# Rework of the attention phase's two shared PSUM banks: q/k low-part split moved to the vector engine, with transposes, projections and P·V products reassigned and reordered on all engines

A Trainium2 kernel in raw Bass, reviewed for correctness before it was run.

## The reference

~~~python
import numpy as np
import jax
import jax.numpy as jnp
def _softmax(x, axis=-1):
    return jax.nn.softmax(x, axis=axis)
def _gelu(x):
    return jax.nn.gelu(x, approximate=True)
def _silu(x):
    return jax.nn.silu(x)
def _sigmoid(x):
    return jax.nn.sigmoid(x)
def _layernorm(x, axis=-1, eps=1e-05):
    m = jnp.mean(x, axis=axis, keepdims=True)
    v = jnp.var(x, axis=axis, keepdims=True)
    return (x - m) / jnp.sqrt(v + eps)
def _scatter_add(tgt, idx, src, axis=0):
    return tgt.at[idx].add(src)
def _segment_sum(src, seg, n):
    return jax.ops.segment_sum(src, seg, n)
kernel_name = 'mk_prb_d1_jaxref_r8_66ae17'
def setup_inputs(seed: int=0):
    np.random.seed(seed)
    _w = jnp.asarray
    def _L0_attn_setup():
        import jax, jax.numpy as jnp
        import numpy as np
        HIDDEN = 256
        HEADS = 16
        HEAD_DIM = HIDDEN // HEADS
        NEG = -10000000000.0
        key = jax.random.key(seed)
        k1, k2, k3 = jax.random.split(key, 3)
        x = jax.random.normal(k1, (2, 256, HIDDEN), dtype=jnp.float32)
        w_qkv = jax.random.normal(k2, (HIDDEN, 3 * HIDDEN), dtype=jnp.float32) / np.sqrt(HIDDEN)
        w_out = jax.random.normal(k3, (HIDDEN, HIDDEN), dtype=jnp.float32) / np.sqrt(HIDDEN)
        return {'x': x, 'w_qkv': w_qkv, 'w_out': w_out}
    _L0_attn_in = _L0_attn_setup()
    def _L0_ffn_setup():
        import jax, jax.numpy as jnp
        import numpy as np
        BF16 = jnp.bfloat16
        E4M3 = jnp.float8_e4m3fn
        FEATURES = 256
        HIDDEN = 1024
        B, S = (4, 256)
        def _qdot(x, w, out_dtype=BF16):
            return jnp.dot(x.astype(E4M3), w.astype(E4M3), preferred_element_type=out_dtype)
        key = jax.random.key(seed)
        k1, k2, k3 = jax.random.split(key, 3)
        x = jax.random.normal(k1, (B, S, FEATURES), dtype=BF16)
        w_gating = jax.random.normal(k2, (2, FEATURES, HIDDEN), dtype=jnp.float32) / np.sqrt(FEATURES)
        w_linear = jax.random.normal(k3, (HIDDEN, FEATURES), dtype=jnp.float32) / np.sqrt(HIDDEN)
        return {'x': x, 'w_gating': w_gating, 'w_linear': w_linear}
    _L0_ffn_in = _L0_ffn_setup()
    _d = {'L0_attn_x': _L0_attn_in['x'], 'L0_attn_w_qkv': _L0_attn_in['w_qkv'], 'L0_attn_w_out': _L0_attn_in['w_out'], 'L0_ffn_w_gating': _L0_ffn_in['w_gating'], 'L0_ffn_w_linear': _L0_ffn_in['w_linear']}
    _x0 = _d['L0_attn_x']
    _d['L0_attn_x'] = jax.random.normal(jax.random.fold_in(jax.random.key(seed), 1), (16, 256, 256), dtype=_x0.dtype)
    del _x0
    return _d
def reference(L0_attn_x, L0_attn_w_qkv, L0_attn_w_out, L0_ffn_w_gating, L0_ffn_w_linear):
    def _L0_attn_ref(x, w_qkv, w_out):
        import jax, jax.numpy as jnp
        import numpy as np
        HIDDEN = 256
        HEADS = 16
        HEAD_DIM = HIDDEN // HEADS
        NEG = -10000000000.0
        b, s, _ = x.shape
        qkv = x @ w_qkv
        qkv = qkv.reshape(b, s, 3, HEADS, HEAD_DIM)
        q, k, v = (qkv[:, :, 0], qkv[:, :, 1], qkv[:, :, 2])
        scale = jnp.sqrt(jnp.float32(HEAD_DIM)).astype(x.dtype)
        q = q / scale
        scores = jnp.einsum('bqhd,bkhd->bhqk', q, k)
        causal_mask = jnp.arange(s)[:, None] >= jnp.arange(s)[None, :]
        scores = jnp.where(causal_mask[None, None], scores, NEG)
        attn = jax.nn.softmax(scores, axis=-1)
        out = jnp.einsum('bhqk,bkhd->bqhd', attn, v).reshape(b, s, HIDDEN)
        return out @ w_out
    def _L0_ffn_ref(x, w_gating, w_linear):
        import jax, jax.numpy as jnp
        import numpy as np
        BF16 = jnp.bfloat16
        E4M3 = jnp.float8_e4m3fn
        FEATURES = 256
        HIDDEN = 1024
        B, S = (4, 256)
        def _qdot(x, w, out_dtype=BF16):
            return jnp.dot(x.astype(E4M3), w.astype(E4M3), preferred_element_type=out_dtype)
        ff_gate = _qdot(x, w_gating[0])
        gate_value = jax.nn.gelu(ff_gate)
        ff1 = _qdot(x, w_gating[1])
        activations = gate_value * ff1
        outputs = _qdot(activations, w_linear)
        return outputs
    x = L0_attn_x
    xn = _layernorm(x, axis=-1)
    x = x + _L0_attn_ref(xn, L0_attn_w_qkv, L0_attn_w_out) + _L0_ffn_ref(xn, L0_ffn_w_gating, L0_ffn_w_linear)
    return x
_drawn_inputs = setup_inputs
def setup_inputs(seed=0):
    import zlib
    import numpy as np
    out = dict(_drawn_inputs(seed))
    spreads = {}
    factors = {}
    for name, (base, spread) in spreads.items():
        noise = np.random.default_rng([zlib.crc32(name.encode()), seed]).standard_normal(out[name].shape)
        drawn = base * np.exp(spread * noise) if base else spread * noise
        out[name] = jnp.asarray(drawn.astype(out[name].dtype))
    for name, factor in factors.items():
        out[name] = (out[name] * factor).astype(out[name].dtype)
    return out
~~~

## The kernel before

This version passed the check below.

Parts that the change does not touch are left out, as marked.

~~~python
from contextlib import ExitStack
import concourse.bass as bass
from concourse import mybir
F32 = mybir.dt.float32
F32R = mybir.dt.float32r
BF16 = mybir.dt.bfloat16
FP8 = mybir.dt.float8e4
ALU = mybir.AluOpType
ACT = mybir.ActivationFunctionType
AXIS_X = mybir.AxisListType.X
P = 128
EPS = 1e-5
MASKED = -1e30
def attention_ffn(nc, x, w_qkv, w_out, w_gating, w_linear, out):
    B, S, D = x.shape
    H = 16
    DH = D // H
    HID = w_linear.shape[0]
    KD = D // P
    TILES = B * S // P
    CT = 4
    C = CT * P
    CHUNKS = TILES // CT
    J = HID // P
    QT = S // P
    HG = 4
    PAIRS = H // 2
    UNITS = 6
    GROUPS = 4
    NB = 4
    ROW = P // 2 - 1
    WARM_UP = 30
    Q_SCALE = DH ** -0.5
    QLO, QHI, KHI, KLO = range(4)
    x_tiles = x.rearrange("b (t p) d -> p (b t) d", p=P)
    out_tiles = out.rearrange("b (t p) d -> b p t d", p=P)
    xt_store = nc.dram_tensor("xt_store", (B, P, 2 * KD, S), F32, kind="Internal").ap()
    ctx = ExitStack()
    with ctx:
        def sb(name, shape, dt):
            return ctx.enter_context(nc.sbuf_tensor(name, shape, dt))
        def sem(name):
            return ctx.enter_context(nc.semaphore(name))
# ... lines 44 to 63 left out
        ident = sb("ident", [P, P], F32)
        spare = sb("spare", [2 * DH, 2, S], F32)
        pick = sb("pick", [P, 2, P], BF16)
        above = sb("above", [P, P // 2], BF16)
        xs = [sb(f"xs{i}", [P, 2, KD, S], F32R) for i in range(2)]
        qk_part = sb("qk_part", [P, 2, 4, S], F32R)
        v_aug = [sb(f"v_aug{i}", [P, QT, H, 2 * DH], F32) for i in range(3)]
        row_max = sb("row_max", [P, 2, QT, H], F32)
        neg_max = [sb(f"neg_max{i}", [PAIRS, S], F32R) for i in range(2)]
        qk_raw = w_raw[:, 1, :].rearrange("p (g a s) -> p g a s", g=2, a=2)
        y = [w_raw[:, 0, i * QT * D:(i + 1) * QT * D].rearrange("p (t d) -> p t d", t=QT) for i in range(2)]
        r_den = sb("r_den", [P, H], F32)
        o_by_q = xn[:, 0:2, :].rearrange("p t s -> p (t s)")
        ot_raw = xn[:, 2:4, :]
        o_norm = sb("o_norm", [P, S], F32)
        ot_part = xt_part[:, :, :, 0:S]
        ps = ctx.enter_context(nc.psum_tensor("ps", [P, 8, 512], F32))
        gate_ps, up_ps, xt_ps = [ps[:, i, :] for i in (0, 1)], [ps[:, i, :] for i in (2, 3)], [ps[:, i, :] for i in (4, 5)]
        exp_ps, max_ps, misc = ps[:, 0:3, :], ps[:, 3:6, :], ps[:, 6:8, :]
# ... lines 83 to 93 left out
        down_ready, ffn_done, residual_done = sem("down_ready"), sem("ffn_done"), sem("residual_done")
        xs_in = [sem(f"xs_in{i}") for i in range(2)]
        qk_ready = [sem(f"qk_ready{i}") for i in range(2)]
        qk_hi = [sem(f"qk_hi{i}") for i in range(2)]
        qk_lo = [sem(f"qk_lo{i}") for i in range(2)]
        v_ones, spare_made, stack_spare = sem("v_ones"), sem("spare_made"), sem("stack_spare")
        v_ready, v_done = sem("v_ready"), sem("v_done")
        stacked = [sem(f"stacked{i}") for i in range(2)]
        max_ready, max_done = sem("max_ready"), sem("max_done")
        qk_copied = [sem(f"qk_copied{i}") for i in range(2)]
        maxt_ready = [sem(f"maxt_ready{i}") for i in range(2)]
        neg_done = [sem(f"neg_done{i}") for i in range(2)]
        neg_in = [sem(f"neg_in{i}") for i in range(2)]
        exp_ready, exp_done = sem("exp_ready"), sem("exp_done")
        p_masked = [sem(f"p_masked{i}") for i in range(2)]
        pv_ready, o_by_q_done = sem("pv_ready"), sem("o_by_q_done")
        den_done, o_norm_done = sem("den_done"), sem("o_norm_done")
        ot_ready, ot_hi, ot_lo, ot_used = sem("ot_ready"), sem("ot_hi"), sem("ot_lo"), sem("ot_used")
        y_copied, y_done = sem("y_copied"), sem("y_done")
        y_stored = [sem(f"y_stored{i}") for i in range(2)]
        block = ctx.enter_context(nc.Block())
        def ffn_steps(step, project):
            for c in range(CHUNKS):
                step(c, c < CHUNKS - 1, c < CHUNKS - 2)
# ... lines 118 to 125 left out
        def settled(eng):
            eng.nop(nofuse=True)
        def no_projection(b):
            pass
        def has(b):
            return 0 <= b < B
        def turned(b, c):
            return 2 * b + c + 1
        def pv_bank(b, c):
            return misc[:, 1 if c == 0 or b == B - 1 else 0, :]
        @block.sync
        def _(sp):
            def load_x(c, n, done):
                sp.dma_start(xres[:, c * CT:(c + n) * CT, :], x_tiles[:, c * CT:(c + n) * CT, :]).then_inc(done, 16)
            for i in range(2):
                half = slice(i * CT // 2, (i + 1) * CT // 2)
                sp.dma_start(xres[:, half, :], x_tiles[:, half, :]).then_inc(x0_in[i], 16)
            def load_wg(i):
                half = slice(i * HID // 2, (i + 1) * HID // 2)
# ... lines 145 to 158 left out
            store_xt(0)
            sp.dma_start(w_raw[:, :, 0:3 * D], w_qkv.rearrange("(k p) n -> p k n", p=P)).then_inc(wq_in, 16)
            sp.dma_start(w_raw[:, :, 3 * D:4 * D], w_out.rearrange("(k p) n -> p k n", p=P)).then_inc(wq_in, 16)
            load_x(4, 1, x_in[3])
            for c in range(1, CHUNKS - 3):
# ... lines 164 to 180 left out
            def fill_stack(b, g):
                sp.wait_ge(qk_lo[g], b + 1)
                if b >= NB:
                    sp.wait_ge(exp_ready, 2 * (GROUPS * (b - NB) + 2 * (g + 1)))
                half = slice(4 * g, 4 * g + 4)
                for slot, parts in enumerate((slice(QHI, KLO), slice(QHI, KLO + 1, 2), slice(QLO, KLO, 2))):
                    sp.dma_start(stack[b % NB][slot:P:4, half, :, :].bitcast(F32),
                                 qk_part[:, g, parts, :].bitcast(F32)).then_inc(stacked[g], 16)
            def place_max(b, c):
                sp.wait_ge(neg_done[c], b + 1)
                sp.dma_start(stack[b % NB][ROW:P:64, 4 * c:4 * c + 4, 0, :].bitcast(F32),
                             neg_max[c][:, :].bitcast(F32)).then_inc(neg_in[c], 16)
            def store_y(b):
                sp.wait_ge(y_done, b + 1)
# ... lines 195 to 199 left out
            for g in range(2):
                fill_stack(0, g)
            store_xt(CHUNKS - 2)
            load_xs(2)
            sp.wait_ge(stack_spare, 16 * NB)
            for g in range(2):
                fill_stack(1, g)
            store_xt(CHUNKS - 1)
            for s in range(B + 3):
                if s == B:
                    place_max(s - 1, 1)
                if s >= 1 and has(s + 1):
                    fill_stack(s + 1, 0)
                    fill_stack(s + 1, 1)
                if has(s - 1) and s < B:
                    place_max(s - 1, 1)
                if has(s + 3):
                    load_xs(s + 3)
                if has(s - 3):
                    store_y(s - 3)
                if has(s):
                    place_max(s, 0)
            for i in range(2):
                sp.wait_ge(y_stored[i], 16 * (B // 2))
        @block.gpsimd
        def _(pool):
            chain = [0]
            def link(ins):
                chain[0] += 1
                ins.then_inc(const_step, 1)
                pool.wait_ge(const_step, chain[0])
            nc.gpsimd.memset(minus_half[:], -0.5)
            nc.gpsimd.memset(ident[:], 0.0)
# ... lines 233 to 236 left out
            def find_rstd(c):
                pool.wait_ge(stats_done, c + 1)
                settled(pool)
                nc.gpsimd.tensor_scalar(var_eps[:], mean_var[:, :, 1], EPS, None, ALU.add).then_inc(eps_added, 1)
                pool.wait_ge(eps_added, c + 1)
                nc.gpsimd.tensor_tensor(rstd[:], var_eps[:], minus_half[:], ALU.pow).then_inc(rstd_done, 1)
            find_rstd(0)
            find_rstd(1)
            def step(c, has_next, has_stats):
                if has_stats:
                    find_rstd(c + 2)
                for i in range(2):
                    pool.wait_ge(ffn_done, 2 * c + i + 1)
                    t = c * CT + 2 * i
                    nc.gpsimd.tensor_tensor(xres[:, bass.ds(t, 2), :], xres[:, bass.ds(t, 2), :], ffn[:, i],
                                            ALU.add).then_inc(residual_done, 1)
                if at(c, 1):
                    pool.wait_ge(wq_in, 32)
                    nc.gpsimd.tensor_scalar(w_raw[:, :, 0:D], w_raw[:, :, 0:D], Q_SCALE, None, ALU.mult).then_inc(wq_scaled, 1)
            def make_masks():
                for i in range(2):
# ... lines 258 to 261 left out
                for half in range(2):
# ... lines 263 to 265 left out
                    link(last)
                nc.gpsimd.memset(v_aug[2][:, :, :, :], 1.0).then_inc(v_ones, 1)
                link(nc.gpsimd.memset(spare[:, :, :], 0.0))
                for u in range(2):
                    for row, side, first, many, value in ((0, 0, 0, 64, MASKED), (0, 1, 64, 64, 1.0), (1, 0, P, 64, MASKED),
                                                          (1, 1, P + 64, 64, 1.0), (DH - 1, 1, 0, S, 1.0)):
                        part = spare[:, side, first:first + many]
                        last = nc.gpsimd.affine_select(part, part, pattern=[[0, many]], compare_op=ALU.not_equal, fill=value,
                                                       base=-(DH * u + row), channel_multiplier=1)
                        if u == 0 or row < DH - 1:
                            link(last)
                last.then_inc(spare_made, 1)
            make_masks()
            def split_qk(b, g):
                pool.wait_ge(qk_hi[g], b + 1)
                pool.wait_ge(qk_copied[g], b + 1)
                nc.gpsimd.tensor_tensor(qk_part[:, g, QLO:KLO + 1:3, :], qk_raw[:, g, :, :], qk_part[:, g, QHI:KLO, :].bitcast(F32),
                                        ALU.subtract).then_inc(qk_lo[g], 1)
            def first_batches(b):
                for g in range(2):
                    split_qk(b, g)
            ffn_steps(step, first_batches)
            def mask(b, c, ii):
                h = GROUPS * b + 2 * c + ii
                pool.wait_ge(exp_done, 2 * h + 1)
                width = 2 * P if ii else P
                diag = arena[:, 3 * c + 2 * ii, :, :].rearrange("p e (h q) -> p (e h) q", q=width)[:, :, 0:P]
                nc.gpsimd.affine_select(diag, diag, pattern=[[0, 1024 // width], [1, P]], compare_op=ALU.is_ge, fill=0.0,
                                        base=0, channel_multiplier=-1).then_inc(p_masked[c], 1)
                pool.wait_ge(exp_done, 2 * h + 2)
                diag = arena[:, 3 * c + 1, ii, :].rearrange("p (h q) -> p h q", q=2 * P)[:, :, 0:P]
                nc.gpsimd.affine_select(diag, diag, pattern=[[0, 2], [1, P]], compare_op=ALU.is_ge, fill=0.0,
                                        base=0, channel_multiplier=-1).then_inc(p_masked[c], 1)
            def split_ot(b, c):
                pool.wait_ge(ot_hi, 2 * b + c + 1)
                nc.gpsimd.tensor_tensor(ot_part[:, 1, c, :], ot_raw[:, c, :], ot_part[:, 0, c, :].bitcast(F32),
                                        ALU.subtract).then_inc(ot_lo, 1)
            def add_x(b):
                pool.wait_ge(y_copied, b + 1)
                nc.gpsimd.tensor_tensor(y[b % 2][:, :, :], y[b % 2][:, :, :], xres[:, b * QT:(b + 1) * QT, :], ALU.add).then_inc(y_done, 1)
            for s in range(B + 3):
                if has(s - 2):
                    mask(s - 2, 1, 1)
                if s >= 1 and has(s + 1):
                    split_qk(s + 1, 0)
                    split_qk(s + 1, 1)
                if has(s - 1):
                    mask(s - 1, 0, 0)
                    mask(s - 1, 0, 1)
                if has(s - 3):
                    add_x(s - 3)
                if has(s - 1):
                    mask(s - 1, 1, 0)
                if has(s - 2):
                    split_ot(s - 2, 0)
                    split_ot(s - 2, 1)
        @block.vector
        def _(dve):
            def tile(c, i):
                return xres[:, bass.ds(c * CT + i, 1), :].rearrange("p a d -> p (a d)")
            def find_stats(c, i):
                if at(c, 0) and i % 2 == 0:
                    dve.wait_ge(x0_in[i // 2], 16)
                elif i == 0:
                    dve.wait_ge(x_in[c - 1], 16)
                ins = nc.vector.bn_stats(stats[:, i, :], tile(c, i))
                if i == CT - 1:
                    ins.then_inc(stats_step, 1)
            def aggregate(c):
                dve.wait_ge(stats_step, c + 1)
                settled(dve)
                for i in range(CT):
                    last = nc.vector.bn_aggr(mean_var[:, i, :], stats[:, i, :])
                last.then_inc(stats_done, 1)
            def normalize(c, i):
                if i == 0:
                    dve.wait_ge(rstd_done, c + 1)
                    if not at(c, 0):
                        dve.wait_ge(xt_ready, KD * c)
                ins = nc.vector.tensor_scalar(xn[:, i, :], tile(c, i), mean_var[:, i, 0:1], rstd[:, i:i + 1],
                                              ALU.subtract, ALU.mult)
                if i == CT - 1:
                    ins.then_inc(xn_done, 1)
            def split_xt(c):
                for k in range(KD):
                    dve.wait_ge(xt_hi, KD * c + k + 1)
                    nc.vector.tensor_tensor(xt_part[:, 1, k, :], xt_ps[k][:], xt_part[:, 0, k, :].bitcast(F32),
                                            ALU.subtract).then_inc(xt_lo, 1)
            for i in range(2):
                nc.vector.memset(v_aug[i][:, :, :, :], 1.0).then_inc(v_ones, 1)
            for i in range(CT):
                find_stats(0, i)
            aggregate(0)
            for i in range(CT):
                normalize(0, i)
            dve.wait_ge(wg_in[0], 16)
            half = slice(0, HID // 2)
            nc.vector.tensor_copy(wg8[:, :, :, half], wg_raw[:, :, :, half], saturate=False).then_inc(wg_cast[0], 1)
            for i in range(CT):
                find_stats(1, i)
            dve.wait_ge(wg_in[1], 16)
            half = slice(HID // 2, HID)
            nc.vector.tensor_copy(wg8[:, 1, :, half], wg_raw[:, 1, :, half], saturate=False).then_inc(wg_cast[1], 1)
            aggregate(1)
            def split_wq(i):
                cols = slice(i * D, (i + 1) * D)
                dve.wait_ge(wq_hi_done, i + 1)
                for k in range(KD):
                    last = nc.vector.tensor_tensor(by_row(wq_part[:, 1, k, cols], i), by_head(w_raw[:, k, cols], i),
                                                   by_row(wq_part[:, 0, k, cols].bitcast(F32), i), ALU.subtract)
                last.then_inc(wq_split, 1)
            def step(c, has_next, has_stats):
                for j in range(J):
                    dve.wait_ge(gelu_done, J * c + j + 1)
                    dve.wait_ge(up_ready, J * c + j + 1)
                    settled(dve)
                    nc.vector.tensor_tensor(act8[:, j, :], up_ps[j % 2][:], gate[:, j % 2, :], ALU.mult, saturate=False).then_inc(act_done, 1)
                    if c == 0 and j == 0:
                        split_xt(0)
                    if has_next and j % 2 == 0:
                        normalize(c + 1, j // 2)
                if has_stats:
                    for i in range(CT):
                        find_stats(c + 2, i)
                if has_next:
                    split_xt(c + 1)
                if has_stats:
                    aggregate(c + 2)
                if 2 <= c <= 5:
                    split_wq(c - 2)
            ffn_steps(step, no_projection)
            def find_max(b, c, ii):
                g = GROUPS * b + 2 * c + ii
                dve.wait_ge(max_ready, 2 * g + 1)
                if c == ii == 0 and b >= 2:
                    dve.wait_ge(maxt_ready[1], b - 1)
                heads, width = (2, 2 * P) if ii else (4, P)
                to = row_max[:, b % 2, ii, PAIRS * c:PAIRS * (c + 1)].rearrange("p (u h) -> p u h", u=2)
                nc.vector.tensor_reduce(to[:, :, 4 - heads:4], max_ps[:, 0:2, :].rearrange("p e (h k) -> p e h k", k=width),
                                        axis=AXIS_X, op=ALU.max).then_inc(max_done, 1)
                dve.wait_ge(max_ready, 2 * g + 2)
                nc.vector.tensor_reduce(row_max[:, b % 2, 1, PAIRS * c + 4 * ii:PAIRS * c + 4 * ii + 2],
                                        max_ps[:, 2, :].rearrange("p (h k) -> p h k", k=2 * P),
                                        axis=AXIS_X, op=ALU.max).then_inc(max_done, 1)
            def o_to_rows(b, c):
                dve.wait_ge(pv_ready, 2 * b + c + 1)
                nc.vector.transpose(o_by_q, pv_bank(b, c)).then_inc(o_by_q_done, 1)
            def normalize_o(b, c):
                done = 2 * b + c + 1
                o = o_by_q.rearrange("p (k e) -> p k e", e=2 * DH)
                dve.wait_ge(o_by_q_done, done)
                nc.vector.reciprocal(r_den[:, :], o[:, :, DH]).then_inc(den_done, 1)
                dve.wait_ge(den_done, done)
                nc.vector.tensor_tensor(o_norm[:, :].rearrange("p (k u d) -> p u k d", u=2, d=DH),
                                        o.rearrange("p (u k) e -> p u k e", u=2)[:, :, :, 0:DH],
                                        r_den[:, :].rearrange("p (u k) -> p u k", u=2).unsqueeze(3).broadcast_to([P, 2, S // 32, DH]),
                                        ALU.mult).then_inc(o_norm_done, 1)
                dve.wait_ge(o_norm_done, done)
                if b >= 1:
                    dve.wait_ge(ot_lo, done - 2)
                nc.vector.transpose(ot_raw[:, c, :], o_norm[:, :]).then_inc(ot_ready, 1)
            for s in range(B + 2):
                if has(s - 2):
                    o_to_rows(s - 2, 0)
                if has(s):
                    find_max(s, 0, 0)
                if has(s - 2):
                    normalize_o(s - 2, 0)
                if has(s):
                    find_max(s, 0, 1)
                if has(s - 2):
                    o_to_rows(s - 2, 1)
                if has(s):
                    find_max(s, 1, 0)
                if has(s - 2):
                    normalize_o(s - 2, 1)
                if has(s):
                    find_max(s, 1, 1)
        @block.scalar
        def _(act):
            def evacuate_xt(c):
                for k in range(KD):
                    act.wait_ge(xt_ready, KD * c + k + 1)
                    settled(act)
                    nc.scalar.copy(x8[:, k, :], xt_ps[k][:], saturate=False).then_inc(x8_done, 1)
                if c >= 1:
                    act.wait_ge(xt_stored, 16 * (C // S) * c)
                for k in range(KD):
                    nc.scalar.copy(xt_part[:, 0, k, :], xt_ps[k][:]).then_inc(xt_hi, 1)
            evacuate_xt(0)
            def step(c, has_next, has_stats):
                for j in range(J):
                    act.wait_ge(gate_ready, J * c + j + 1)
                    if j >= 2:
                        act.wait_ge(act_done, J * c + j - 1)
                    nc.scalar.activation(gate[:, j % 2, :], gate_ps[j % 2][:], ACT.Gelu_apprx_tanh).then_inc(gelu_done, 1)
                    if at(c, 0) and j == 1:
                        half = slice(HID // 2, HID)
                        act.wait_ge(wg_in[1], 16)
                        nc.scalar.copy(wg8[:, 0, :, half], wg_raw[:, 0, :, half], saturate=False).then_inc(wg_cast[1], 1)
                    if at(c, 0) and j >= J // 2:
                        rows = slice(2 * j - J, 2 * j - J + 2)
                        act.wait_ge(wl_in, 16)
                        nc.scalar.copy(wl8[:, rows, :], wl_raw[:, rows, :], saturate=False).then_inc(wl_cast, 1)
                    if 2 <= c <= 5 and j == 4:
                        if c == 2:
                            act.wait_ge(wq_scaled, 1)
                        cols = slice((c - 2) * D, (c - 1) * D)
                        for k in range(KD):
# ... lines 475 to 478 left out
                for i in range(2):
                    act.wait_ge(down_ready, 2 * c + i + 1)
                    if c >= 1:
                        act.wait_ge(residual_done, 2 * c + i - 1)
                    nc.scalar.copy(ffn[:, i], down_ps[i].rearrange("p (t d) -> p t d", t=2)).then_inc(ffn_done, 1)
            def copy_qk(b, g):
                act.wait_ge(qk_ready[g], b + 1)
                if b >= 1:
                    act.wait_ge(stacked[g], 48 * b)
                made = misc[:, g, :].rearrange("p (a s) -> p a s", a=2)
                nc.scalar.copy(qk_part[:, g, QHI:KLO, :], made).then_inc(qk_hi[g], 1)
                if b >= 1:
                    act.wait_ge(qk_lo[g], b)
                nc.scalar.copy(qk_raw[:, g, :, :], made).then_inc(qk_copied[g], 1)
            def evacuate_v(b):
                act.wait_ge(v_ready, b + 1)
                if b < 3:
                    act.wait_ge(v_ones, 3)
                else:
                    act.wait_ge(pv_ready, 2 * (b - 2))
                nc.scalar.copy(v_aug[b % 3][:, :, :, 0:DH], misc[:, 1 if b else 0, :].rearrange("p (t h d) -> p t h d", t=QT, h=H)).then_inc(v_done, 1)
            def negate_max(b, c):
                act.wait_ge(maxt_ready[c], b + 1)
                if b >= 1:
                    act.wait_ge(neg_in[c], 16 * b)
                nc.scalar.mul(neg_max[c][:, :], misc[0:PAIRS, c, 0:S], -1.0).then_inc(neg_done[c], 1)
            def exponent(b, c, ii):
                h = GROUPS * b + 2 * c + ii
                act.wait_ge(exp_ready, 2 * h + 1)
                if b >= 1 and ii == 0:
                    act.wait_ge(pv_ready, 2 * (b - 1) + c + 1)
                nc.scalar.activation(arena[:, 3 * c + 2 * ii, :, :], exp_ps[:, 0:2, :], ACT.Exp).then_inc(exp_done, 1)
                act.wait_ge(exp_ready, 2 * h + 2)
                nc.scalar.activation(arena[:, 3 * c + 1, ii, :], exp_ps[:, 2, :], ACT.Exp).then_inc(exp_done, 1)
            def round_ot(b, c):
                act.wait_ge(ot_ready, 2 * b + c + 1)
                if b == 0:
                    act.wait_ge(xt_stored, 16 * B)
                else:
                    act.wait_ge(ot_used, 2 * b + c - 1)
                nc.scalar.copy(ot_part[:, 0, c, :], ot_raw[:, c, :]).then_inc(ot_hi, 1)
            def copy_y(b):
                act.wait_ge(ot_used, 2 * b + 2)
                if b >= 2:
                    act.wait_ge(y_stored[b % 2], 16 * (b // 2))
                nc.scalar.copy(y[b % 2][:, :, :], misc[:, 0, :].rearrange("p (t d) -> p t d", t=QT)).then_inc(y_copied, 1)
            def first_batches(b):
                copy_qk(b, 0)
                copy_qk(b, 1)
                if b == 0:
                    evacuate_v(0)
            ffn_steps(step, first_batches)
            for s in range(B + 3):
                if has(s - 2):
                    exponent(s - 2, 1, 1)
                if s >= 1 and has(s + 1):
                    copy_qk(s + 1, 0)
                    copy_qk(s + 1, 1)
                if s == B:
                    negate_max(s - 1, 1)
                if has(s - 1):
                    exponent(s - 1, 0, 0)
                if has(s - 1) and s < B:
                    negate_max(s - 1, 1)
                if has(s - 1):
                    exponent(s - 1, 0, 1)
                if has(s + 1):
                    evacuate_v(s + 1)
                if has(s - 3):
                    copy_y(s - 3)
                if has(s - 2):
                    round_ot(s - 2, 0)
                if has(s - 1):
                    exponent(s - 1, 1, 0)
                if has(s):
                    negate_max(s, 0)
                if has(s - 2):
                    round_ot(s - 2, 1)
        @block.tensor
        def _(pe):
            def transpose_x(c):
                pe.wait_ge(xn_done, c + 1)
                for k in range(KD):
                    if c >= 1:
                        pe.wait_ge(xt_lo, KD * (c - 1) + k + 1)
# ... lines 564 to 574 left out
            def step(c, has_next, has_stats):
# ... lines 576 to 591 left out
                        last = nc.tensor.matmul(up_ps[j % 2][:], wg8[:, 1, k, j * P:(j + 1) * P], x8[:, k, :],
                                                start=(k == 0), stop=(k == KD - 1))
                    last.then_inc(up_ready, 1)
                if has_next:
                    transpose_x(c + 1)
                if not started:
                    pe.wait_ge(wl_cast, J // 2)
                for i in range(2):
                    if c >= CHUNKS - 2:
                        pe.wait_ge(*((v_done, 1) if i == 0 and c == CHUNKS - 2 else (qk_copied[i], c - CHUNKS + 3)))
                    elif started:
                        pe.wait_ge(ffn_done, 2 * (c - 1) + i + 1)
                        settled(pe)
                    for t in range(2):
                        for j in range(J):
                            tok = (2 * i + t) * P
                            if i == t == 0 and j in (0, J - 1):
                                pe.wait_ge(act_done, J * c + (J - 1 if j == 0 else J))
                                settled(pe)
                            last = nc.tensor.matmul(down_ps[i][:, t * D:(t + 1) * D], act8[:, j, tok:tok + P], wl8[:, j, :],
                                                    start=(j == 0), stop=(j == J - 1))
                    last.then_inc(down_ready, 1)
            TERMS = [(a, z, kt) for a, z in ((0, 0), (0, 1), (1, 0)) for kt in range(KD)]
            def project_qk(b, u):
# ... lines 616 to 622 left out
                last.then_inc(qk_ready[u], 1)
            def project_v(b):
                for t in range(QT):
                    for i, (a, z, kt) in enumerate(TERMS):
                        last = nc.tensor.matmul(misc[:, 1 if b else 0, t * D:(t + 1) * D], xs[b % 2][:, z, kt, t * P:(t + 1) * P],
                                                wq_part[:, a, kt, 2 * D:3 * D], start=(i == 0), stop=(i == len(TERMS) - 1))
                last.then_inc(v_ready, 1)
            def first_batches(b):
                if b == 0:
                    pe.wait_ge(wq_split, 4)
                pe.wait_ge(ffn_done, 2 * (CHUNKS - 2 + b))
                for g in range(2):
                    project_qk(b, g)
                if b == 0:
                    pe.wait_ge(qk_copied[0], 1)
                    project_v(0)
            ffn_steps(step, first_batches)
            def put_mask(bank, rows, heads, i):
                width = 512 // heads
                first = width - P + 64 * i
                nc.tensor.matmul(max_ps[:, bank, :].rearrange("p (h k) -> p h k", k=width)[:, :, first:first + 64],
                                 pick[rows, i, :], above[rows, :].unsqueeze(1).broadcast_to([64, heads, 64]),
                                 start=(i == 0), stop=False, skip_group_check=True)
            def scores(maxima, exps):
# ... lines 647 to 704 left out
            def times_v(b, c):
                va = v_aug[b % 3]
                pe.wait_ge(p_masked[c], GROUPS * (b + 1))
                if c == 0:
                    pe.wait_ge(v_done, b + 1)
                for u in range(2):
                    for kt in range(QT):
# ... lines 712 to 715 left out
                                cols = arena[:, 3 * c, u, i * P:(i + 1) * P]
                            last = nc.tensor.matmul(pv_bank(b, c)[32 * i:32 * i + 32, u * S + kt * P:(u + 1) * S],
                                                    va[:, kt, 2 * (HG * c + i) + u, :], cols,
                                                    start=(kt == 0), stop=(kt == QT - 1), tile_position=(0, 32 * i),
                                                    skip_group_check=True)
                last.then_inc(pv_ready, 1)
            def transpose_max(b, c):
                pe.wait_ge(max_done, 2 * (GROUPS * b + 2 * (c + 1)))
                for t in range(QT):
                    last = nc.tensor.transpose(misc[0:PAIRS, c, t * P:(t + 1) * P],
                                               row_max[:, b % 2, t, PAIRS * c:PAIRS * (c + 1)], ident[:])
                last.then_inc(maxt_ready[c], 1)
            def project_out(b, c):
                pe.wait_ge(ot_lo, 2 * b + c + 1)
                for t in range(QT):
                    for i, (a, z) in enumerate(((0, 0), (0, 1), (1, 0))):
                        last = nc.tensor.matmul(misc[:, 0, t * D:(t + 1) * D], ot_part[:, z, c, t * P:(t + 1) * P],
                                                wq_part[:, a, c, 3 * D:4 * D], start=(c == t == i == 0), stop=(c == 1 and i == 2),
                                                skip_group_check=True)
                last.then_inc(ot_used, 1)
            pe.wait_ge(act_done, J * CHUNKS)
            pe.wait_ge(xt_lo, KD * CHUNKS)
            pe.wait_ge(spare_made, 1)
            for s in range(B + 3):
                if has(s) or has(s - 2):
                    scores((s, 0, 0) if has(s) else None, (s - 2, 1, 1) if has(s - 2) else None)
                if s >= 1 and has(s + 1):
                    pe.wait_ge(neg_done[0], s)
                    project_qk(s + 1, 0)
                    pe.wait_ge(*((o_by_q_done, turned(s - 2, 0)) if s >= 2 else (v_done, 2)))
                    project_qk(s + 1, 1)
                if s == B:
                    pe.wait_ge(o_by_q_done, turned(s - 2, 0))
                    transpose_max(s - 1, 1)
                if has(s) or has(s - 1):
                    scores((s, 0, 1) if has(s) else None, (s - 1, 0, 0) if has(s - 1) else None)
                if has(s - 1) and s < B:
                    pe.wait_ge(*((qk_copied[1], s + 2) if has(s + 1) else (o_by_q_done, turned(s - 2, 0))))
                    transpose_max(s - 1, 1)
                if has(s - 2) and s <= B:
                    pe.wait_ge(*((qk_copied[0], s + 2) if has(s + 1) else (neg_done[0], s)))
                    times_v(s - 2, 1)
                if has(s) or has(s - 1):
                    scores((s, 1, 0) if has(s) else None, (s - 1, 0, 1) if has(s - 1) else None)
                if has(s + 1):
                    pe.wait_ge(*((neg_done[1], s) if s >= 1 else (ffn_done, 2 * CHUNKS)))
                    project_v(s + 1)
                if has(s - 3):
                    pe.wait_ge(*((o_by_q_done, turned(s - 2, 1)) if s <= B else (y_copied, s - 3)))
                    for c in range(2):
                        project_out(s - 3, c)
                if s == B + 1:
                    pe.wait_ge(o_by_q_done, turned(s - 2, 0))
                    times_v(s - 2, 1)
                if has(s) or has(s - 1):
                    scores((s, 1, 1) if has(s) else None, (s - 1, 1, 0) if has(s - 1) else None)
                if has(s):
                    pe.wait_ge(*((y_copied, s - 2) if s >= 3 else (o_by_q_done, 2) if s == 2 else
                                 (qk_copied[0], 3) if s == 1 else (ffn_done, 2 * CHUNKS)))
                    transpose_max(s, 0)
                if has(s - 1):
                    pe.wait_ge(*((v_done, s + 2) if has(s + 1) else (neg_done[1], s)))
                    times_v(s - 1, 0)
_INS = ["L0_attn_x", "L0_attn_w_qkv", "L0_attn_w_out", "L0_ffn_w_gating", "L0_ffn_w_linear"]
_OUTS = [((16, 256, 256), "float32")]
def kernel(**inputs):
    import numpy as _np
    import concourse.bacc as _bacc
    from concourse import mybir as _mybir
    from concourse.bass_utils import run_bass_kernel_spmd as _run
    nc = _bacc.Bacc("TRN2", target_bir_lowering=False, num_devices=1)
    arrays, args = {}, []
    for name in _INS:
        a = _np.ascontiguousarray(inputs[name])
        arrays[f"in_{name}_dram"] = a
        args.append(nc.dram_tensor(f"in_{name}_dram", a.shape, _mybir.dt.from_np(a.dtype), kind="ExternalInput").ap())
    for i, (shape, dtype) in enumerate(_OUTS):
        dt = _mybir.dt.from_np(_np.dtype(dtype))
        args.append(nc.dram_tensor(f"out_{i}_dram", shape, dt, kind="ExternalOutput").ap())
# ... lines 795 to 799 left out
~~~

## The change

The q/k low part was computed on GpSimd from an SBUF copy that ScalarE made of the PSUM result. The vector engine can read PSUM itself, so `split_qk` moves there and the copy, `qk_raw` and `qk_copied` all go. The two `misc` banks are then given fixed roles: bank 0 holds q/k group 0, both P·V halves and the output projection, while bank 1 holds q/k group 1, both row-max transposes and the V projection. The max transposes come earlier in the trip, so the negated maxima reach the stack sooner, and every PE wait is rewritten for the new bank order.

~~~diff
--- before.py
+++ after.py
@@ -69,9 +69,8 @@
         qk_part = sb("qk_part", [P, 2, 4, S], F32R)
         v_aug = [sb(f"v_aug{i}", [P, QT, H, 2 * DH], F32) for i in range(3)]
         row_max = sb("row_max", [P, 2, QT, H], F32)
         neg_max = [sb(f"neg_max{i}", [PAIRS, S], F32R) for i in range(2)]
-        qk_raw = w_raw[:, 1, :].rearrange("p (g a s) -> p g a s", g=2, a=2)
         y = [w_raw[:, 0, i * QT * D:(i + 1) * QT * D].rearrange("p (t d) -> p t d", t=QT) for i in range(2)]
         r_den = sb("r_den", [P, H], F32)
         o_by_q = xn[:, 0:2, :].rearrange("p t s -> p (t s)")
         ot_raw = xn[:, 2:4, :]
@@ -99,9 +98,8 @@
         v_ones, spare_made, stack_spare = sem("v_ones"), sem("spare_made"), sem("stack_spare")
         v_ready, v_done = sem("v_ready"), sem("v_done")
         stacked = [sem(f"stacked{i}") for i in range(2)]
         max_ready, max_done = sem("max_ready"), sem("max_done")
-        qk_copied = [sem(f"qk_copied{i}") for i in range(2)]
         maxt_ready = [sem(f"maxt_ready{i}") for i in range(2)]
         neg_done = [sem(f"neg_done{i}") for i in range(2)]
         neg_in = [sem(f"neg_in{i}") for i in range(2)]
         exp_ready, exp_done = sem("exp_ready"), sem("exp_done")
@@ -131,9 +129,9 @@
             return 0 <= b < B
         def turned(b, c):
             return 2 * b + c + 1
         def pv_bank(b, c):
-            return misc[:, 1 if c == 0 or b == B - 1 else 0, :]
+            return misc[:, 1 if 2 * b + c == 2 * B - 1 else 0, :]
         @block.sync
         def _(sp):
             def load_x(c, n, done):
                 sp.dma_start(xres[:, c * CT:(c + n) * CT, :], x_tiles[:, c * CT:(c + n) * CT, :]).then_inc(done, 16)
@@ -205,21 +203,19 @@
             for g in range(2):
                 fill_stack(1, g)
             store_xt(CHUNKS - 1)
             for s in range(B + 3):
-                if s == B:
+                if has(s - 1):
                     place_max(s - 1, 1)
                 if s >= 1 and has(s + 1):
                     fill_stack(s + 1, 0)
                     fill_stack(s + 1, 1)
-                if has(s - 1) and s < B:
-                    place_max(s - 1, 1)
+                if has(s):
+                    place_max(s, 0)
                 if has(s + 3):
                     load_xs(s + 3)
                 if has(s - 3):
                     store_y(s - 3)
-                if has(s):
-                    place_max(s, 0)
             for i in range(2):
                 sp.wait_ge(y_stored[i], 16 * (B // 2))
         @block.gpsimd
         def _(pool):
@@ -275,17 +271,9 @@
                         if u == 0 or row < DH - 1:
                             link(last)
                 last.then_inc(spare_made, 1)
             make_masks()
-            def split_qk(b, g):
-                pool.wait_ge(qk_hi[g], b + 1)
-                pool.wait_ge(qk_copied[g], b + 1)
-                nc.gpsimd.tensor_tensor(qk_part[:, g, QLO:KLO + 1:3, :], qk_raw[:, g, :, :], qk_part[:, g, QHI:KLO, :].bitcast(F32),
-                                        ALU.subtract).then_inc(qk_lo[g], 1)
-            def first_batches(b):
-                for g in range(2):
-                    split_qk(b, g)
-            ffn_steps(step, first_batches)
+            ffn_steps(step, no_projection)
             def mask(b, c, ii):
                 h = GROUPS * b + 2 * c + ii
                 pool.wait_ge(exp_done, 2 * h + 1)
                 width = 2 * P if ii else P
@@ -305,11 +293,8 @@
                 nc.gpsimd.tensor_tensor(y[b % 2][:, :, :], y[b % 2][:, :, :], xres[:, b * QT:(b + 1) * QT, :], ALU.add).then_inc(y_done, 1)
             for s in range(B + 3):
                 if has(s - 2):
                     mask(s - 2, 1, 1)
-                if s >= 1 and has(s + 1):
-                    split_qk(s + 1, 0)
-                    split_qk(s + 1, 1)
                 if has(s - 1):
                     mask(s - 1, 0, 0)
                     mask(s - 1, 0, 1)
                 if has(s - 3):
@@ -392,9 +377,16 @@
                 if has_stats:
                     aggregate(c + 2)
                 if 2 <= c <= 5:
                     split_wq(c - 2)
-            ffn_steps(step, no_projection)
+            def split_qk(b, g):
+                dve.wait_ge(qk_hi[g], b + 1)
+                nc.vector.tensor_tensor(qk_part[:, g, QLO:KLO + 1:3, :], misc[:, g, :].rearrange("p (a s) -> p a s", a=2),
+                                        qk_part[:, g, QHI:KLO, :].bitcast(F32), ALU.subtract).then_inc(qk_lo[g], 1)
+            def first_batches(b):
+                for g in range(2):
+                    split_qk(b, g)
+            ffn_steps(step, first_batches)
             def find_max(b, c, ii):
                 g = GROUPS * b + 2 * c + ii
                 dve.wait_ge(max_ready, 2 * g + 1)
                 if c == ii == 0 and b >= 2:
@@ -430,8 +422,11 @@
                 if has(s):
                     find_max(s, 0, 0)
                 if has(s - 2):
                     normalize_o(s - 2, 0)
+                if s >= 1 and has(s + 1):
+                    split_qk(s + 1, 0)
+                    split_qk(s + 1, 1)
                 if has(s):
                     find_max(s, 0, 1)
                 if has(s - 2):
                     o_to_rows(s - 2, 1)
@@ -486,11 +481,8 @@
                 if b >= 1:
                     act.wait_ge(stacked[g], 48 * b)
                 made = misc[:, g, :].rearrange("p (a s) -> p a s", a=2)
                 nc.scalar.copy(qk_part[:, g, QHI:KLO, :], made).then_inc(qk_hi[g], 1)
-                if b >= 1:
-                    act.wait_ge(qk_lo[g], b)
-                nc.scalar.copy(qk_raw[:, g, :, :], made).then_inc(qk_copied[g], 1)
             def evacuate_v(b):
                 act.wait_ge(v_ready, b + 1)
                 if b < 3:
                     act.wait_ge(v_ones, 3)
@@ -500,9 +492,9 @@
             def negate_max(b, c):
                 act.wait_ge(maxt_ready[c], b + 1)
                 if b >= 1:
                     act.wait_ge(neg_in[c], 16 * b)
-                nc.scalar.mul(neg_max[c][:, :], misc[0:PAIRS, c, 0:S], -1.0).then_inc(neg_done[c], 1)
+                nc.scalar.mul(neg_max[c][:, :], misc[0:PAIRS, 1, 0:S], -1.0).then_inc(neg_done[c], 1)
             def exponent(b, c, ii):
                 h = GROUPS * b + 2 * c + ii
                 act.wait_ge(exp_ready, 2 * h + 1)
                 if b >= 1 and ii == 0:
@@ -530,29 +522,26 @@
             ffn_steps(step, first_batches)
             for s in range(B + 3):
                 if has(s - 2):
                     exponent(s - 2, 1, 1)
+                if has(s - 1):
+                    negate_max(s - 1, 1)
                 if s >= 1 and has(s + 1):
                     copy_qk(s + 1, 0)
                     copy_qk(s + 1, 1)
-                if s == B:
-                    negate_max(s - 1, 1)
                 if has(s - 1):
                     exponent(s - 1, 0, 0)
-                if has(s - 1) and s < B:
-                    negate_max(s - 1, 1)
-                if has(s - 1):
                     exponent(s - 1, 0, 1)
+                if has(s):
+                    negate_max(s, 0)
+                if has(s - 3):
+                    copy_y(s - 3)
                 if has(s + 1):
                     evacuate_v(s + 1)
-                if has(s - 3):
-                    copy_y(s - 3)
                 if has(s - 2):
                     round_ot(s - 2, 0)
                 if has(s - 1):
                     exponent(s - 1, 1, 0)
-                if has(s):
-                    negate_max(s, 0)
                 if has(s - 2):
                     round_ot(s - 2, 1)
         @block.tensor
         def _(pe):
@@ -597,9 +586,9 @@
                 if not started:
                     pe.wait_ge(wl_cast, J // 2)
                 for i in range(2):
                     if c >= CHUNKS - 2:
-                        pe.wait_ge(*((v_done, 1) if i == 0 and c == CHUNKS - 2 else (qk_copied[i], c - CHUNKS + 3)))
+                        pe.wait_ge(*((v_done, 1) if i == 0 and c == CHUNKS - 2 else (qk_lo[i], c - CHUNKS + 3)))
                     elif started:
                         pe.wait_ge(ffn_done, 2 * (c - 1) + i + 1)
                         settled(pe)
                     for t in range(2):
@@ -633,9 +622,9 @@
                 pe.wait_ge(ffn_done, 2 * (CHUNKS - 2 + b))
                 for g in range(2):
                     project_qk(b, g)
                 if b == 0:
-                    pe.wait_ge(qk_copied[0], 1)
+                    pe.wait_ge(qk_lo[0], 1)
                     project_v(0)
             ffn_steps(step, first_batches)
             def put_mask(bank, rows, heads, i):
                 width = 512 // heads
@@ -721,9 +710,9 @@
                 last.then_inc(pv_ready, 1)
             def transpose_max(b, c):
                 pe.wait_ge(max_done, 2 * (GROUPS * b + 2 * (c + 1)))
                 for t in range(QT):
-                    last = nc.tensor.transpose(misc[0:PAIRS, c, t * P:(t + 1) * P],
+                    last = nc.tensor.transpose(misc[0:PAIRS, 1, t * P:(t + 1) * P],
                                                row_max[:, b % 2, t, PAIRS * c:PAIRS * (c + 1)], ident[:])
                 last.then_inc(maxt_ready[c], 1)
             def project_out(b, c):
                 pe.wait_ge(ot_lo, 2 * b + c + 1)
@@ -738,44 +727,41 @@
             pe.wait_ge(spare_made, 1)
             for s in range(B + 3):
                 if has(s) or has(s - 2):
                     scores((s, 0, 0) if has(s) else None, (s - 2, 1, 1) if has(s - 2) else None)
+                if has(s - 1):
+                    pe.wait_ge(*((v_done, s + 1) if has(s) else (neg_done[0], s)))
+                    transpose_max(s - 1, 1)
                 if s >= 1 and has(s + 1):
-                    pe.wait_ge(neg_done[0], s)
+                    pe.wait_ge(*((o_by_q_done, turned(s - 2, 0)) if s >= 2 else (ffn_done, 2 * CHUNKS)))
                     project_qk(s + 1, 0)
-                    pe.wait_ge(*((o_by_q_done, turned(s - 2, 0)) if s >= 2 else (v_done, 2)))
+                    pe.wait_ge(neg_done[1], s)
                     project_qk(s + 1, 1)
-                if s == B:
-                    pe.wait_ge(o_by_q_done, turned(s - 2, 0))
-                    transpose_max(s - 1, 1)
                 if has(s) or has(s - 1):
                     scores((s, 0, 1) if has(s) else None, (s - 1, 0, 0) if has(s - 1) else None)
-                if has(s - 1) and s < B:
-                    pe.wait_ge(*((qk_copied[1], s + 2) if has(s + 1) else (o_by_q_done, turned(s - 2, 0))))
-                    transpose_max(s - 1, 1)
                 if has(s - 2) and s <= B:
-                    pe.wait_ge(*((qk_copied[0], s + 2) if has(s + 1) else (neg_done[0], s)))
+                    pe.wait_ge(*((qk_lo[0], s + 2) if has(s + 1) else (o_by_q_done, turned(s - 2, 0))))
                     times_v(s - 2, 1)
                 if has(s) or has(s - 1):
                     scores((s, 1, 0) if has(s) else None, (s - 1, 0, 1) if has(s - 1) else None)
-                if has(s + 1):
-                    pe.wait_ge(*((neg_done[1], s) if s >= 1 else (ffn_done, 2 * CHUNKS)))
-                    project_v(s + 1)
+                if has(s):
+                    pe.wait_ge(*((ffn_done, 2 * CHUNKS) if s == 0 else (qk_lo[1], s + 2) if has(s + 1) else (neg_done[1], s)))
+                    transpose_max(s, 0)
                 if has(s - 3):
-                    pe.wait_ge(*((o_by_q_done, turned(s - 2, 1)) if s <= B else (y_copied, s - 3)))
+                    pe.wait_ge(*((o_by_q_done, turned(s - 2, 1)) if s <= B else
+                                 (o_by_q_done, turned(s - 2, 0)) if s == B + 1 else (y_copied, s - 3)))
                     for c in range(2):
                         project_out(s - 3, c)
+                if has(s + 1):
+                    pe.wait_ge(neg_done[0], s + 1)
+                    project_v(s + 1)
                 if s == B + 1:
-                    pe.wait_ge(o_by_q_done, turned(s - 2, 0))
+                    pe.wait_ge(neg_done[1], B)
                     times_v(s - 2, 1)
                 if has(s) or has(s - 1):
                     scores((s, 1, 1) if has(s) else None, (s - 1, 1, 0) if has(s - 1) else None)
-                if has(s):
-                    pe.wait_ge(*((y_copied, s - 2) if s >= 3 else (o_by_q_done, 2) if s == 2 else
-                                 (qk_copied[0], 3) if s == 1 else (ffn_done, 2 * CHUNKS)))
-                    transpose_max(s, 0)
                 if has(s - 1):
-                    pe.wait_ge(*((v_done, s + 2) if has(s + 1) else (neg_done[1], s)))
+                    pe.wait_ge(*((y_copied, s - 2) if s >= 3 else (o_by_q_done, 2) if s == 2 else (qk_lo[0], 3)))
                     times_v(s - 1, 0)
 _INS = ["L0_attn_x", "L0_attn_w_qkv", "L0_attn_w_out", "L0_ffn_w_gating", "L0_ffn_w_linear"]
 _OUTS = [((16, 256, 256), "float32")]
 def kernel(**inputs):
~~~

## The check

The check is the build for the chip, then a run in the instruction-level simulator with its race detector on. The run must end, and the outputs must be finite and agree with the reference within bounds. The ways it can end:

A. it passes
B. a data race: two accesses to the same memory (SBUF, PSUM or DRAM) that nothing orders, a PSUM bank conflict among them
C. a semaphore race: a wait that different increments can meet, or an increment or clear that is not ordered with a wait and can change what the wait sees
D. deadlock or hang: instructions wait on each other for ever, whether the build finds the cycle, the simulator stops, or the run times out
E. NaN or inf turns up in an output or on the way
F. wrong values: finite, but they differ from the reference by more than the check allows
G. a read of memory that was never written or still holds another tile's data, or an access out of bounds
H. the build refuses the kernel: no space, an operand or instruction that the hardware rules do not allow, or a check of the builder such as low-precision accumulation
I. the chip stops the program with an error

## The review, before the run

Trips are numbered `s` and B = 16. The risk lies in `misc` bank reuse first, then in cycles between the reordered engine programs.

**Bank 0.** PE order per trip is `project_qk(s+1,0)`, `times_v(s-2,1)`, `project_out(s-3)`, `times_v(s-1,0)`.
- `project_qk` waits `o_by_q_done, turned(s-2,0)`, which releases the previous trip's `times_v(s-2,0)`. At s=1 it waits `ffn_done` 16, the last reader of the FFN's down result.
- `times_v(s-2,1)` waits `qk_lo[0], s+2`. That is `split_qk(s+1,0)`, which itself waited `qk_hi`, so the ScalarE read is covered too. At s=15 and 16 nothing was projected, and the wait is `turned(s-2,0)`.
- `project_out(s-3)` waits `turned(s-2,1)` up to s=16. At s=17 it waits `turned(15,0)`, because `times_v(15,1)` lives in bank 1. At s=18 it waits `y_copied` 15.
- `times_v(s-1,0)` waits `y_copied, s-2`. At s=2 the wait is `o_by_q_done` 2, and at s=1 it is `qk_lo[0]` 3. Each names the true last user.

**Bank 1.** PE order is `transpose_max(s-1,1)`, `project_qk(s+1,1)`, `transpose_max(s,0)`, `project_v(s+1)`.
- The waits are `v_done, s+1`; `neg_done[1], s`; `qk_lo[1], s+2`; `neg_done[0], s+1`. Each is the preceding reader's count.
- Tail: s=15 uses `neg_done[1]` 15 before `transpose_max(15,0)`. s=16 uses `neg_done[0]` 16. s=17 uses `neg_done[1]` 16 before `times_v(15,1)`.
- `negate_max` and `transpose_max` both moved to `misc[0:PAIRS, 1, ...]`.

**FFN boundary.** `project_v(0)` overwrites bank 0 after `qk_lo[0], 1`. The down matmuls of the last two chunks wait `v_done` 1 or `qk_lo[i]` 1 and 2. DVE's `first_batches(0)` needs only `qk_hi`, which comes from ScalarE and PE work before chunk 6. `split_wq` finishes inside step 5, ahead of it. `store_xt(6)` follows `fill_stack(0,*)`, which needs only that early `qk_lo`.

**Cycles in the main loop.**
- ScalarE's order (exp, `negate_max(s-1,1)`, `copy_qk`, two exps, `negate_max(s,0)`, `copy_y`, `evacuate_v`) matches PE's production order.
- DVE runs `split_qk` before `find_max(s,0,1)`. It needs `project_qk`, which PE issues before that score group.
- `normalize_o(s-2,0)`, ahead of the split, needs `ot_lo` from the previous Pool trip.
- `evacuate_v(s+1)` needs `pv_ready` 2(s-1), given by `times_v(s-2,1)` earlier in the trip.
- SP takes `place_max(s,0)` before `load_xs(s+3)`. PE's V projection also follows `neg_done[0]`, so nothing is inverted.
- DVE covers 18 trips, enough for `o_to_rows(15,1)`. `split_qk` runs for b=2..15 plus the first two, so `qk_lo` ends at 16.

**Buffers.**
- `qk_part`: ScalarE waits `stacked[g], 48*b` before overwriting, so the DMA readers and DVE's earlier split are finished. DVE inherits that order through `qk_hi`.
- `stack`: `place_max(s,0)` can now overlap the c=1 maxima of the same batch. It writes pairs `4*c:4*c+4`, that is 0–3, while c=1 uses pairs 4–7. The c=0 maxima are finished through `max_done`.
- `row_max`: `maxt_ready[1], b-1` still covers both transposes, since PE runs c=0 first.
- `v_aug`, `arena`, `neg_max` and `ot_part` keep their guards with unchanged counts.

**Operands and numerics.** The new subtract has one PSUM input and one SBUF input, all from partition 0, with shape [128,2,256] and an F32R output. `split_xt` already does this. The skill's PSUM page allows VectorE at most one PSUM tensor input, which holds here. Output parts 0 and 3 do not overlap input parts 1 and 2. The value matches the old raw-minus-high. Accumulation groups in each bank still open and close without interleaving with another tenant's.

**Semaphores.** `qk_lo` changes producer entirely, so it still has one incrementing engine. No shown use of `qk_copied` or `qk_raw` survives.

**Least trust.** Bank 0 has four tenants per trip and special tails at s=15..18. The unseen `load_xs` and `scores` bodies also matter. In the shown code `project_v` stays the last reader of `xs`, and each `scores` input is produced early enough.

Chances: A 87%, B 4%, C 1%, D 4%, E 0.5%, F 2%, G 0.5%, H 1%, I 0%.
Forecast: A.

## The result

The version passed the check. It also gave the right result on a Trainium2 chip.

## Why

The version passed the build and the simulator with its race detector, and gave the right result on a chip. No run with a wait left out is shown, so the slips below come from tracing and were not run. B is 16, and `s` is the trip number.

**Bank 0.** PE uses it per trip in the order `project_qk(s+1,0)`, `times_v(s-2,1)`, `project_out(s-3)`, `times_v(s-1,0)`. Each waits for the last reader of the one before.
- `times_v(s-2,1)` waits `(qk_lo[0], s + 2)`. That count comes from DVE's `split_qk(s+1,0)`, which had waited `qk_hi`, so one wait covers both readers.
- `times_v(s-1,0)` waits `(y_copied, s - 2)`, which is `copy_y(s-3)`.

**The tail.** `pv_bank` now puts only `times_v(15,1)` in bank 1, so `times_v(15,0)`, issued in trip 16, sits in bank 0.
- In trip 17 `project_out(14)` waits `(o_by_q_done, turned(s - 2, 0)) if s == B + 1`, count 31, which is the transpose of that result.
- The old line would have waited `y_copied` 14 there, which `copy_y(13)` meets in trip 16. `project_out(14)` could then have overwritten the product of batch 15 before DVE read it.

**Bank 1.** The order is `transpose_max(s-1,1)`, `project_qk(s+1,1)`, `transpose_max(s,0)`, `project_v(s+1)`. The waits are `v_done` s+1, `neg_done[1]` s, `qk_lo[1]` s+2 and `neg_done[0]` s+1, again each the last reader's count. Both ends of the max path name bank 1: the transpose and `negate_max` each use `misc[0:PAIRS, 1, ...]`.

**ScalarE and vector reads of one bank.** The Trainium skill's PSUM page says two engines on one bank and quadrant at the same time collide, reads against reads included. `dve.wait_ge(qk_hi[g], b + 1)` puts the DVE read after ScalarE's.

**Program order.** Three moves are needed to avoid a cycle.
- On ScalarE `negate_max(s-1,1)` now precedes `copy_qk(s+1,1)`. In the old order, at s=1, ScalarE would stand at `copy_qk(2,1)` with `negate_max(0,1)` behind it. PE would stand at `pe.wait_ge(neg_done[1], s)` with `project_qk(2,1)` behind that: a deadlock.
- On ScalarE `negate_max(s,0)` now precedes `evacuate_v(s+1)`. In the old order ScalarE would wait in trip 0 for `project_v(1)`, while PE waits `neg_done[0]` 1 ahead of it.
- On DVE `split_qk` stands before `o_to_rows(s-2,1)`. If it stood after, DVE at s=2 would wait for `times_v(0,1)`, which PE holds behind `qk_lo[0]` 4.

**Buffers and numbers.** `act.wait_ge(stacked[g], 48 * b)` keeps ScalarE off `qk_part` until the three DMAs of every earlier batch have landed, and DVE inherits that through `qk_hi`. The dropped wait on `qk_lo` guarded only `qk_raw`. The subtraction takes the fp32 PSUM value that `qk_raw` used to copy, so the low part is unchanged. It has one PSUM tensor input, within the limit that page gives.

**Not settled.** The bodies of `scores`, `load_xs` and `project_qk` and part of `ffn_steps` are left out, so their own waits are known only through the pass. Whether each new wait is necessary was not tested. No timing is shown.

## On a chip

A simulator pass leaves open how the engines overlap in real time on the shared banks, where the Trainium skill's PSUM page says colliding accesses end in an error status or wrong data. Here the code's semaphores separate every pair traced and the chip result agreed; how many chip runs were made is not shown.

## The review in hindsight

The forecast was right. What decided it was listing the tenants of each bank in PE order and matching each wait to the previous tenant's last reader, tails included. The best step was "At s=17 it waits `turned(15,0)`, because `times_v(15,1)` lives in bank 1". The reason is incomplete: that the later product is in bank 1 explains why `turned(15,1)` is not the wait. The hazard itself is that `times_v(15,0)` has moved into bank 0, where the old `y_copied` wait would have been too weak.

The cycle check was thinner. "DVE runs `split_qk` before `find_max(s,0,1)`" is true, but the limit that the new waits set on its place is `o_to_rows(s-2,1)`, which the review did not name. It waits for `times_v(s-2,1)`, which now waits for `qk_lo[0]`. The review also called the ScalarE order matching without showing that two of its moves are required by the new PE waits.

## What to carry to other kernels

When work that shares a PSUM bank is reordered, write the tenants of each bank in issue order and check that every wait names or covers the last reader of the tenant just before, with a count that reaches its read, in the first and last trips as well. When a reader moves to another engine, also order it against the other engine's read of the same bank, since the Trainium skill's PSUM page counts read against read as a collision. Then check that each engine consumes in the order in which the new waits let results appear, because a correct wait becomes a deadlock when its increment stands behind an instruction that needs the waiter.
